# A change to a kernel

A Trainium2 kernel in Tile for eight cores. Each change is traced through the code before it is run; then its result is given, and at the end why.

## The inputs

From the reference program:

~~~python
kernel_name = 'mk_seq_preln_d1_jaxref_r4_55715e'
~~~

The reference program's inputs, by name, type and shape, before any split over the cores:

~~~text
L0_attn_x: bfloat16 [16, 512, 256]
L0_attn_ln0_w: bfloat16 [256]
L0_attn_ln0_b: bfloat16 [256]
L0_attn_ln1_w: bfloat16 [4, 256]
L0_attn_ln1_b: bfloat16 [4, 256]
L0_attn_ln2_w: bfloat16 [4, 256]
L0_attn_ln2_b: bfloat16 [4, 256]
L0_attn_time_decay: bfloat16 [4, 256]
L0_attn_time_first: bfloat16 [4, 256]
L0_attn_tmk: bfloat16 [4, 256]
L0_attn_tmv: bfloat16 [4, 256]
L0_attn_tmr: bfloat16 [4, 256]
L0_attn_Wk: bfloat16 [4, 256, 256]
L0_attn_Wv: bfloat16 [4, 256, 256]
L0_attn_Wr: bfloat16 [4, 256, 256]
L0_attn_Wo: bfloat16 [4, 256, 256]
L0_attn_cmk: bfloat16 [4, 256]
L0_attn_cmr: bfloat16 [4, 256]
L0_attn_Wck: bfloat16 [4, 1024, 256]
L0_attn_Wcv: bfloat16 [4, 256, 1024]
L0_attn_Wcr: bfloat16 [4, 256, 256]
L0_ffn_Wc: bfloat16 [256, 32, 4]
L0_ffn_bc: bfloat16 [32, 4]
L0_ffn_W1: bfloat16 [32, 4, 256, 32]
L0_ffn_b1: bfloat16 [32, 4, 32]
L0_ffn_W2: bfloat16 [32, 4, 256, 32]
L0_ffn_b2: bfloat16 [32, 4, 256]
~~~

## The kernel

This version passes the check below.

~~~python
from concourse import mybir
import concourse.bass as bass
F32 = mybir.dt.float32
BF = mybir.dt.bfloat16
F16 = mybir.dt.float16
A = mybir.AluOpType
AF = mybir.ActivationFunctionType
L, T, C, FF, NB = 4, 512, 256, 1024, 2
EPS = 1e-5
P0 = -12000.0
BIG = 1e30
LN16 = 2.772588722239781
RMIN = -36.0
def input_shard_spec():
    return {"L0_attn_x": (("core_a", "core_b", "hbm"), None, None)}
def kernel(tc, ins, outs):
    from contextlib import ExitStack
    with ExitStack() as st:
        _build(tc, ins, outs, st)
def _build(tc, ins, outs, st):
    nc = tc.nc
    v, g, s, pe = nc.vector, nc.gpsimd, nc.scalar, nc.tensor
    out = outs[0]
    ins = {k: a[tuple(slice(None) for _ in a.shape)] for k, a in ins.items()}
    out = out[:, :, :]
    X = {k[len("L0_attn_"):]: a for k, a in ins.items() if k.startswith("L0_attn_")}
    M = {k[len("L0_ffn_"):]: a for k, a in ins.items() if k.startswith("L0_ffn_")}
    cst = st.enter_context(tc.sbuf_pool(name="cst", bufs=1))
    wk = st.enter_context(tc.sbuf_pool(name="wk", bufs=2))
    psA = st.enter_context(tc.psum_pool(name="psA", bufs=4))
    psF = st.enter_context(tc.psum_pool(name="psF", bufs=4))
    def pa(dt=F32, name="pa"):
        return psA.tile([128, 512 if dt is F32 else 1024], dt, name=name, tag="pa")
    def pf(dt=F32, name="pf"):
        return psF.tile([128, 512 if dt is F32 else 1024], dt, name=name, tag="pf")
    s.preload_act_table_set("natural_log_exp_and_others")
    x0 = [cst.tile([128, 4, C], BF, name=f"x0_{b}") for b in range(NB)]
    for b in range(NB):
        nc.sync.dma_start(out=x0[b][:], in_=X["x"][b].rearrange("(i p) c -> p i c", p=128))
    lnw0 = cst.tile([128, C], BF, name="lnw0")
    lnb0 = cst.tile([128, C], BF, name="lnb0")
    nc.scalar.dma_start(out=lnw0[:], in_=X["ln0_w"].partition_broadcast(128))
    nc.scalar.dma_start(out=lnb0[:], in_=X["ln0_b"].partition_broadcast(128))
    PN = ["ln1_w", "ln1_b", "ln2_w", "ln2_b", "time_decay", "time_first", "tmk", "tmv", "tmr", "cmk", "cmr"]
    prow = cst.tile([44, C], BF, name="prow")
    for i, n in enumerate(PN):
        nc.scalar.dma_start(out=prow[4 * i:4 * i + 4, :], in_=X[n])
    WS = (("Wk", 256, 256), ("Wv", 256, 256), ("Wr", 256, 256), ("Wo", 256, 256), ("Wck", 1024, 256), ("Wcr", 256, 256),
          ("Wcv", 256, 1024))
    W = {}
    def load_layer(l):
        for n, rows, cols in WS:
            t = wk.tile([128, cols // 128, rows], BF, name="w" + n, tag="w" + n, bufs=2)
            W[n, l] = t
            nc.sync.dma_start_transpose(out=t[:], in_=X[n][l])
    def w_(n, l, kt, lo, hi):
        return W[n, l][:, kt, lo:hi]
    load_layer(0)
    load_layer(1)
    w1 = cst.tile([128, 2, 128, 32], BF, name="w1")
    for dh in range(2):
        nc.sync.dma_start(out=w1[:, dh], in_=M["W1"].rearrange("e s (p h) f -> h p (e s) f", h=2)[dh])
    w2 = wk.tile([128, 32, 8, 32], BF, name="w2", tag="w2", bufs=1)
    for e4 in range(4):
        nc.sync.dma_start(out=w2[32 * e4:32 * e4 + 32],
                          in_=M["W2"].rearrange("e s (p h) f -> s p e h f", h=8)[e4])
    w2t = cst.tile([128, 32, 256], BF, name="w2t")
    wc = cst.tile([128, 2, 128], BF, name="wc")
    nc.sync.dma_start(out=wc[:], in_=M["Wc"].rearrange("(h p) e s -> p h (e s)", p=128))
    b2n = cst.tile([128, 256], BF, name="b2n")
    nc.sync.dma_start(out=b2n[:], in_=M["b2"].rearrange("e s d -> (e s) d"))
    b2p = cst.tile([128, 8, 32], BF, name="b2p")
    g.tensor_copy(b2p[:], b2n[:].rearrange("p (q k) -> p k q", k=8))
    LB = cst.tile([3, 128], BF, name="LB")
    RT = cst.tile([3, 512], BF, name="RT")
    tief = cst.tile([1, 512], F32, name="tief")
    tieh = cst.tile([1, 512], BF, name="tieh")
    tiel = cst.tile([1, 512], BF, name="tiel")
    g.memset(LB[:], 1.0)
    nc.sync.dma_start(out=LB[0:1], in_=M["bc"].rearrange("e s -> (e s)").unsqueeze(0))
    g.iota(tief[:].rearrange("p (a b) -> p a b", b=32), pattern=[[0, 16], [1, 32]], base=0, channel_multiplier=0,
           allow_small_or_imprecise_dtypes=True)
    g.tensor_scalar(tief[:], tief[:], 1e-6 / 31.0, 0.0, A.mult, A.add)
    g.tensor_copy(tieh[:], tief[:])
    g.tensor_tensor(tiel[:], tief[:], tieh[:], A.subtract)
    g.memset(RT[:], 1.0)
    nc.sync.dma_start(out=RT[1:2], in_=tieh[:])
    nc.sync.dma_start(out=RT[2:3], in_=tiel[:])
    def ident(dt, val, name):
        t = cst.tile([128, 128], dt, name=name)
        g.memset(t[:], 0.0)
        g.affine_select(out=t[:], in_=t[:], compare_op=A.not_equal, fill=val, base=0, pattern=[[-1, 128]],
                        channel_multiplier=1)
        return t
    idb = ident(BF, 1.0, "idb")
    idp = ident(F16, 1.0, "idp")
    idn = ident(F16, -1.0, "idn")
    gm = cst.tile([128, 4], F32, name="gm")
    g.memset(gm[:], 1.0)
    g.affine_select(out=gm[:], in_=gm[:], compare_op=A.is_ge, fill=0.0, base=0, pattern=[[-32, 4]], channel_multiplier=1)
    g.affine_select(out=gm[:], in_=gm[:], compare_op=A.is_ge, fill=0.0, base=31, pattern=[[32, 4]], channel_multiplier=-1)
    ln16 = cst.tile([128, 1], F32, name="ln16")
    g.memset(ln16[:], LN16)
    one = cst.tile([128, 1], F32, name="one")
    g.memset(one[:], 1.0)
    nhalf = cst.tile([128, 8], F32, name="nhalf")
    g.memset(nhalf[:], -0.5)
    b1n = cst.tile([32, 128], BF, name="b1n")
    nc.sync.dma_start(out=b1n[:], in_=M["b1"].rearrange("e s f -> (e s f)").rearrange("(j q) -> j q", q=128))
    b1p = pf(BF)
    pe.transpose(b1p[:, 0:32], b1n[:], idb[0:32, 0:32])
    b1T = cst.tile([128, 32], F32, name="b1T")
    v.tensor_copy(b1T[:], b1p[:, 0:32])
    gneg = cst.tile([128, 4], F32, name="gneg")
    g.tensor_scalar(gneg[:], gm[:], BIG, -BIG, A.mult, A.add)
    B1X = cst.tile([128, 32, 4, 16], BF, name="B1X")
    for e in range(4):
        bq = cst.tile([128, 32], F32, name="bq", tag=f"bq{e}")
        g.tensor_scalar(bq[:], b1T[:], gm[:, e:e + 1], gneg[:, e:e + 1], A.mult, A.add)
        g.tensor_copy(B1X[:, :, e, :], bq[:].unsqueeze(2).to_broadcast([128, 32, 16]))
    pps = pf(BF)
    for ct in range(2):
        pe.transpose(pps[:, ct * 64:ct * 64 + 44], prow[:, ct * 128:ct * 128 + 128], idb[0:44, 0:44])
    prm = cst.tile([128, 2, 44], F32, name="prm")
    v.tensor_copy(prm[:], pps[:, 0:128].rearrange("p (a b) -> p a b", b=64)[:, :, 0:44])
    def par(n, l, ct):
        i = PN.index(n) * 4 + l
        return prm[:, ct, i:i + 1]
    prm2 = cst.tile([128, 2, 20], F32, name="prm2")
    v.tensor_scalar(prm2[:], prm[:, :, 24:44], -1.0, 1.0, A.mult, A.add)
    wdec = cst.tile([128, 2, 4], F32, name="wdec")
    s.activation(wdec[:], prm[:, :, 16:20], AF.Exp)
    v.tensor_scalar(wdec[:], wdec[:], -1.0, None, A.mult)
    def par1m(n, l, ct):
        i = (PN.index(n) - 6) * 4 + l
        return prm2[:, ct, i:i + 1]
    xr = [cst.tile([128, 4, C], F32, name=f"xr{b}") for b in range(NB)]
    hA = [cst.tile([128, 2, 513], F16, name=f"hA{b}") for b in range(NB)]
    hF = [cst.tile([128, 2, 513], F16, name=f"hF{b}") for b in range(NB)]
    ppT = [[cst.tile([128, 513], F16, name=f"pp{b}{o}") for o in range(2)] for b in range(NB)]
    aaT = [[cst.tile([128, 513], F16, name=f"aa{b}{o}") for o in range(2)] for b in range(NB)]
    bbT = [[cst.tile([128, 513], F16, name=f"bb{b}{o}") for o in range(2)] for b in range(NB)]
    for b in range(NB):
        g.memset(hA[b][:, :, 0:1], 0.0)
        g.memset(hF[b][:, :, 0:1], 0.0)
        for o in range(2):
            g.memset(ppT[b][o][:, 0:1], P0)
            g.memset(aaT[b][o][:, 0:1], 0.0)
            g.memset(bbT[b][o][:, 0:1], 0.0)
    def stats(src, b):
        st6 = wk.tile([128, 4, 6], F32, name="st6", tag=f"st6{b}")
        mv = wk.tile([128, 4, 2], F32, name="mv", tag=f"mv{b}")
        for i in range(4):
            v.bn_stats(st6[:, i, :], src[:, i, :])
            v.bn_aggr(mv[:, i, :], st6[:, i, :])
        ve = wk.tile([128, 4], F32, name="ve", tag=f"ve{b}")
        rs = wk.tile([128, 4], F32, name="rs", tag=f"rs{b}")
        g.tensor_scalar(ve[:], mv[:, :, 1], 1.0, EPS, A.mult, A.add)
        g.tensor_tensor(rs[:], ve[:], nhalf[:, 0:4], A.pow)
        return mv, rs
    def norm16(src, b):
        mv, rs = stats(src, b)
        z = wk.tile([128, 4, C], F16, name="z", tag=f"z{b}", bufs=1)
        for i in range(4):
            v.tensor_scalar(z[:, i, :], src[:, i, :], mv[:, i, 0:1], rs[:, i:i + 1], A.subtract, A.mult)
        return z
    def to_cm(z, pool):
        pz = pool(F16)
        pzv = pz[:].rearrange("p (c t) -> p c t", c=2)
        for ct in range(2):
            for i in range(4):
                pe.transpose(pzv[:, ct, i * 128:(i + 1) * 128], z[:, i, ct * 128:(ct + 1) * 128], idp[:])
        return pzv
    def ln_cm(src, b, h, wn, bn, l, pool):
        z = norm16(src, b)
        pz = to_cm(z, pool)
        for ct in range(2):
            s.activation(h[:, ct, 1:513], pz[:, ct, :], AF.Identity, scale=par(wn, l, ct), bias=par(bn, l, ct))
    def mix(h, b, n, l, tag):
        xk = wk.tile([128, 2, T], F16, name="xk", tag=f"xk{tag}{b}", bufs=1)
        for ct in range(2):
            ga = wk.tile([128, T], F16, name="ga", tag="ga")
            gb = wk.tile([128, T], F16, name="gb", tag="gb")
            g.tensor_scalar(ga[:], h[:, ct, 0:512], par1m(n, l, ct), 0.0, A.mult, A.add)
            v.tensor_scalar(gb[:], h[:, ct, 1:513], par(n, l, ct), None, A.mult)
            v.tensor_tensor(xk[:, ct, :], ga[:], gb[:], A.add)
        return xk
    def init(b):
        mv, rs = stats(x0[b], b)
        t1 = wk.tile([128, 4], F32, name="t1i", tag=f"t1i{b}")
        t2 = wk.tile([128, 4], F32, name="t2i", tag=f"t2i{b}")
        cb = wk.tile([128, 4], F32, name="cbi", tag=f"cbi{b}")
        g.tensor_tensor(t1[:], rs[:], rs[:], A.mult)
        g.tensor_tensor(t1[:], t1[:], mv[:, :, 1], A.mult)
        g.tensor_scalar(t1[:], t1[:], 1.0, EPS, A.mult, A.add)
        g.tensor_tensor(t2[:], t1[:], nhalf[:, 0:4], A.pow)
        g.tensor_tensor(cb[:], t2[:], rs[:], A.mult)
        y = wk.tile([128, 4, C], F32, name="yi", tag="yi", bufs=1)
        for i in range(4):
            v.tensor_scalar(y[:, i, :], x0[b][:, i, :], mv[:, i, 0:1], cb[:, i:i + 1], A.subtract, A.mult)
        v.tensor_tensor(y[:], y[:], lnw0[:].unsqueeze(1).to_broadcast([128, 4, C]), A.mult)
        v.tensor_tensor(xr[b][:], y[:], lnb0[:].unsqueeze(1).to_broadcast([128, 4, C]), A.add)
    def attn(b, l):
        h = hA[b]
        ln_cm(xr[b], b, h, "ln1_w", "ln1_b", l, pa)
        yield
        xk = mix(h, b, "tmk", l, "k")
        yield
        xv = mix(h, b, "tmv", l, "v")
        yield
        xrr = mix(h, b, "tmr", l, "r")
        rw = wk.tile([128, 2, T], F16, name="rw", tag=f"rw{b}", bufs=1)
        yield
        def proj(n, xx, ot):
            p = pa()
            for ct in range(2):
                pe.matmul(p[:], w_(n, l, ct, ot * 128, ot * 128 + 128), xx[:, ct, :], start=(ct == 0), stop=(ct == 1))
            return p
        for ot in range(2):
            pp, aa, bb = ppT[b][ot], aaT[b][ot], bbT[b][ot]
            wd = wdec[:, ot, l:l + 1]
            kp = proj("Wk", xk, ot)
            v.tensor_tensor_scan(pp[:, 1:513], wd.to_broadcast([128, 512]), kp[:], P0, A.add, A.max)
            yield
            pe.matmul(kp[:], idn[:], pp[:, 1:513], start=False, stop=True, skip_group_check=True)
            e2b = wk.tile([128, T], F16, name="e2b", tag=f"e2b{b}", bufs=1)
            s.activation(e2b[:], kp[:], AF.Exp)
            r1 = pa()
            pe.matmul(r1[:], idp[:], pp[:, 0:512], start=True, stop=False)
            pe.matmul(r1[:], idn[:], pp[:, 1:513], start=False, stop=True)
            e1b = wk.tile([128, T], F32, name="e1b", tag=f"e1b{b}", bufs=1)
            s.activation(e1b[:], r1[:], AF.Exp, bias=wd)
            vp = proj("Wv", xv, ot)
            v16 = wk.tile([128, T], F16, name="v16", tag=f"v16{b}", bufs=1)
            s.activation(v16[:], vp[:], AF.Copy)
            yield
            v.tensor_tensor_scan(bb[:, 1:512], e1b[:, 0:511], e2b[:, 0:511], 0.0, A.mult, A.add)
            e2v = wk.tile([128, T], F16, name="e2v", tag=f"e2v{b}", bufs=1)
            v.tensor_tensor(e2v[:], e2b[:], v16[:], A.mult)
            pe.matmul(kp[:], idp[:], pp[:, 1:513], start=False, stop=False, skip_group_check=True)
            pe.matmul(kp[:], idn[:], pp[:, 0:512], start=False, stop=True, skip_group_check=True)
            y16 = wk.tile([128, T], F16, name="y16", tag=f"t1{b}", bufs=1)
            v.tensor_scalar(y16[:], kp[:], par("time_first", l, ot), 0.0, A.add, A.max)
            pe.matmul(kp[:], idn[:], y16[:], start=False, stop=True, skip_group_check=True)
            E1 = wk.tile([128, T], F16, name="E1", tag=f"E1{b}", bufs=1)
            E2 = wk.tile([128, T], F16, name="E2", tag=f"E2{b}", bufs=1)
            s.activation(E1[:], y16[:], AF.Exp, scale=-1.0)
            s.activation(E2[:], kp[:], AF.Exp, bias=par("time_first", l, ot))
            yield
            v.tensor_tensor_scan(aa[:, 1:512], e1b[:, 0:511], e2v[:, 0:511], 0.0, A.mult, A.add)
            rp = proj("Wr", xrr, ot)
            er = wk.tile([128, T], F32, name="er", tag=f"er{b}", bufs=1)
            v.tensor_scalar(er[:], rp[:], RMIN, None, A.max)
            s.activation(er[:], er[:], AF.Exp, scale=-1.0)
            yield
            t3 = wk.tile([128, T], F16, name="t3", tag=f"t3{b}", bufs=1)
            v.tensor_tensor(t3[:], E1[:], bb[:, 0:512], A.mult)
            dn = pa()
            pe.matmul(dn[:], idp[:], t3[:], start=True, stop=False)
            pe.matmul(dn[:], idp[:], E2[:], start=False, stop=True)
            zz = wk.tile([128, T], F32, name="zz", tag=f"zz{b}", bufs=1)
            v.scalar_tensor_tensor(zz[:], er[:], 1.0, dn[:], A.add, A.mult)
            s.activation(zz[:], zz[:], AF.Ln)
            gg = wk.tile([128, T], F16, name="gg", tag=f"gg{b}", bufs=1)
            s.activation(gg[:], zz[:], AF.Exp, scale=-1.0)
            yield
            t1 = wk.tile([128, T], F16, name="t1", tag=f"t1{b}", bufs=1)
            t2 = wk.tile([128, T], F16, name="t2", tag=f"t2{b}", bufs=1)
            g.tensor_tensor(t2[:], E2[:], v16[:], A.mult)
            v.tensor_tensor(t1[:], E1[:], aa[:, 0:512], A.mult)
            v.tensor_tensor(t1[:], t1[:], t2[:], A.add)
            v.tensor_tensor(rw[:, ot, :], t1[:], gg[:], A.mult)
            yield
        for hh in range(2):
            po = pa()
            for ii in range(2):
                i = hh * 2 + ii
                for ot in range(2):
                    pe.matmul(po[:, ii * 256:ii * 256 + 256], rw[:, ot, i * 128:i * 128 + 128], w_("Wo", l, ot, 0, 256),
                              start=(ot == 0), stop=(ot == 1))
            xs = xr[b][:, 2 * hh:2 * hh + 2, :]
            v.tensor_tensor(xs, xs, po[:].rearrange("p (a c) -> p a c", a=2), A.add)
        yield
    def ffn(b, l):
        h = hF[b]
        ln_cm(xr[b], b, h, "ln2_w", "ln2_b", l, pf)
        yield
        xk = mix(h, b, "cmk", l, "k")
        yield
        xrr = mix(h, b, "cmr", l, "r")
        yield
        kf = wk.tile([128, 8, T], F16, name="kf", tag=f"kf{b}", bufs=1)
        for ft in range(8):
            p = pf()
            for ct in range(2):
                pe.matmul(p[:], w_("Wck", l, ct, ft * 128, ft * 128 + 128), xk[:, ct, :], start=(ct == 0), stop=(ct == 1))
            rl = wk.tile([128, T], F16, name="rl", tag="rl")
            s.activation(rl[:], p[:], AF.Relu, scale=0.25)
            (g if ft % 2 else v).tensor_tensor(kf[:, ft, :], rl[:], rl[:], A.mult)
            if ft % 2:
                yield
        sg = wk.tile([128, 4, C], F16, name="sg", tag=f"rw{b}", bufs=1)
        for hh in range(2):
            p = pf()
            for ii in range(2):
                i = hh * 2 + ii
                for ct in range(2):
                    pe.matmul(p[:, ii * 256:ii * 256 + 256], xrr[:, ct, i * 128:i * 128 + 128], w_("Wcr", l, ct, 0, 256),
                              start=(ct == 0), stop=(ct == 1))
            er = wk.tile([128, T], F32, name="erf", tag=f"er{b}", bufs=1)
            v.tensor_scalar(er[:], p[:], RMIN, None, A.max)
            s.activation(er[:], er[:], AF.Exp, scale=-1.0)
            s.activation(er[:], er[:], AF.Ln, bias=one[:])
            s.activation(sg[:, 2 * hh:2 * hh + 2, :].rearrange("p a c -> p (a c)"), er[:], AF.Exp, scale=-1.0, bias=ln16[:])
            yield
        for hh in range(2):
            p = pf()
            for ii in range(2):
                i = hh * 2 + ii
                for ft in range(8):
                    pe.matmul(p[:, ii * 256:ii * 256 + 256], kf[:, ft, i * 128:i * 128 + 128], w_("Wcv", l, ft, 0, 256),
                              start=(ft == 0), stop=(ft == 7))
            gt = wk.tile([128, 2, C], F32, name="gt", tag=f"zz{b}", bufs=1)
            v.tensor_tensor(gt[:], sg[:, 2 * hh:2 * hh + 2, :], p[:].rearrange("p (a c) -> p a c", a=2), A.mult)
            xs = xr[b][:, 2 * hh:2 * hh + 2, :]
            g.tensor_tensor(xs, xs, gt[:], A.add)
            yield
    def moe(b):
        x1 = xr[b]
        v.tensor_tensor(x1[:], x1[:], x0[b][:], A.add)
        n16 = norm16(x1, b)
        pz = to_cm(n16, pa)
        nT = wk.tile([128, 2, T], F16, name="nT", tag="xkk0", bufs=1)
        s.activation(nT[:], pz, AF.Copy)
        yield
        lg = pa()
        for ct in range(2):
            pe.matmul(lg[:], wc[:, ct, :], nT[:, ct, :], start=(ct == 0), stop=False)
        pe.matmul(lg[:], LB[:], RT[:], start=False, stop=True)
        mx = wk.tile([128, 16], F32, name="mx", tag="mx")
        lgv = lg[:].rearrange("p (n t) -> p n t", t=32)
        v.tensor_reduce(mx[:], lgv, mybir.AxisListType.X, A.max)
        pT = wk.tile([128, 16, 32], F16, name="pT", tag="xkv0", bufs=1)
        v.tensor_tensor(pT[:], lgv, mx[:].unsqueeze(2).to_broadcast([128, 16, 32]), A.is_equal)
        yield
        pq = pa(F16)
        for i in range(4):
            pe.transpose(pq[:, i * 128:i * 128 + 128], pT[:, 4 * i:4 * i + 4, :].rearrange("p a b -> p (a b)"), idp[:])
        bd = wk.tile([128, 4, 4, 128], F16, name="bd", tag="yi", bufs=1)
        for k in range(4):
            v.tensor_scalar(bd[:, :, k, :], pq[:, 0:512].rearrange("p (i e) -> p i e", i=4), gm[:, k:k + 1], None, A.mult)
        yield
        P16 = wk.tile([128, 2, 128, 16], F16, name="P16", tag=f"kf{b}", bufs=1)
        for i in range(4):
            for dh in range(2):
                p = pa()
                pe.matmul(p[:], n16[:, i, :].rearrange("p (m h) -> p h m", h=2)[:, dh, :],
                          bd[:, i].rearrange("p k e -> p (k e)"), start=True, stop=True)
                o = P16[:, dh, :, 4 * i:4 * i + 4].rearrange("p e k -> p k e")
                src = p[:].rearrange("p (k e) -> p k e", k=4)
                if dh:
                    s.activation(o, src, AF.Copy)
                else:
                    v.tensor_copy(o, src)
            yield
        inr = wk.tile([128, 32, 64], F16, name="inr", tag="yi", bufs=1)
        for jb in range(4):
            p = pa()
            pe.matmul(p[:], idb[:], B1X[:, jb * 8:jb * 8 + 8].rearrange("p j e n -> p (j e n)"), start=True, stop=False,
                      skip_group_check=True)
            for jj in range(8):
                j = jb * 8 + jj
                o = p[:, jj * 64:jj * 64 + 64]
                for dh in range(2):
                    pe.matmul(o, w1[:, dh, 4 * j:4 * j + 4, :].rearrange("p e f -> p (e f)"), P16[:, dh, 4 * j:4 * j + 4, :].rearrange("p e n -> p (e n)"),
                              start=False, stop=(dh == 1), skip_group_check=True)
            s.activation(inr[:, jb * 8:jb * 8 + 8, :].rearrange("p a b -> p (a b)"), p[:], AF.Relu)
            yield
        RT16 = wk.tile([128, 2, 128, 16], F16, name="RT16", tag="RT16", bufs=1)
        for jb in range(4):
            for dh in range(2):
                p = pa()
                for jj in range(8):
                    j = jb * 8 + jj
                    pe.matmul(p[:, jj * 64:jj * 64 + 64], w2t[:, j, dh * 128:dh * 128 + 128], inr[:, j, :],
                              start=True, stop=True)
                o = RT16[:, dh, jb * 32:jb * 32 + 32, :].rearrange("p a b -> p (a b)")
                if dh:
                    s.activation(o, p[:], AF.Copy)
                else:
                    v.tensor_copy(o, p[:])
            yield
        R16 = wk.tile([128, 16, 256], F16, name="R16", tag=f"kf{b}", bufs=1)
        for q in range(4):
            p = pa(F16)
            for n in range(4):
                for dh in range(2):
                    pe.transpose(p[:, n * 256 + dh * 128:n * 256 + dh * 128 + 128], RT16[:, dh, :, q * 4 + n], idp[:])
            o = R16[:, q * 4:q * 4 + 4, :].rearrange("p a b -> p (a b)")
            if q % 2:
                s.activation(o, p[:], AF.Copy)
            else:
                v.tensor_copy(o, p[:])
            yield
        mine = wk.tile([128, 4, C], BF, name="mine", tag=f"xkr{b}", bufs=1)
        for i in range(4):
            p = pa()
            po = p[:, 0:256]
            pe.matmul(po, pT[:, 4 * i:4 * i + 4, :].rearrange("p a b -> p (a b)"), b2p[:].rearrange("p a b -> p (a b)"),
                      start=True, stop=True, skip_group_check=True)
            for n in range(4):
                pe.matmul(p[32 * n:32 * n + 32, 0:256], pT[:, 4 * i + n, :], R16[:, 4 * i + n, :],
                          start=False, stop=True, skip_group_check=True, tile_position=(0, 32 * n))
            v.tensor_tensor(mine[:, i, :].rearrange("p (q k) -> p q k", k=8), x1[:, i, :].rearrange("p (q k) -> p q k", k=8),
                            po.rearrange("p (k q) -> p q k", k=8), A.add)
        yield
        every = wk.tile([128, 8, 1024], BF, name="every", tag="w2", bufs=1)
        with tc.collective(replica_groups=[list(range(8))], shared_outs=[every[:]], sems=1) as cc:
            (recv,) = cc.sems
            cc.remote_dma_broadcast_einops(every[:], mine[:].rearrange("p a c -> p (a c)"), remote_sem=recv,
                                           repeat="R p f -> S p R f")
            cc.wait_inc(recv, 16, acquire=[every[:]])
        for r in range(8):
            nc.sync.dma_start(out=out[2 * r + b].rearrange("(i p) c -> p i c", p=128),
                              in_=every[:, r, :].rearrange("p (i c) -> p i c", i=4))
        yield
    def prog(b):
        init(b)
        yield
        for l in range(L):
            yield from attn(b, l)
            yield from ffn(b, l)
            if b == 1 and l < 2:
                load_layer(l + 2)
        yield from moe(b)
    def w2prep():
        for q in range(4):
            v.transpose(w2t[:, q * 8:q * 8 + 8, :].rearrange("p a b -> p (a b)"),
                        w2[:, q * 8:q * 8 + 8].rearrange("p a b c -> p (a b c)"))
    pr = [prog(0), prog(1)]
    LAG = 17
    done = [False, False]
    step = 0
    while not all(done):
        for b in range(NB):
            if b == 1 and step < LAG:
                continue
            if not done[b]:
                try:
                    next(pr[b])
                except StopIteration:
                    done[b] = True
        step += 1
        if step == 60:
            w2prep()
~~~

## The check

Each version is built for the chip and then run in the instruction-level simulator with its race detector on. The run must end, and the outputs must be finite and agree with the reference within bounds. A version can fail by a data race, a semaphore race, a deadlock, NaN or inf, wrong values, a read of memory that it has not written, or a refusal by the build. The simulator fills memory that was never written with NaN and refuses most reads of bytes that still belong to an earlier tile. Tile gives a tile its slot at its first write; tiles of one tag take their slots in the order in which the code first writes them, while other ready work may be reordered; a deadlock over slots is found when the kernel is built.

## Change 1, to the kernel above

~~~diff
--- before.py
+++ after.py
@@ -35,57 +35,96 @@
         return psF.tile([128, 512 if dt is F32 else 1024], dt, name=name, tag="pf")
     s.preload_act_table_set("natural_log_exp_and_others")
     x0 = [cst.tile([128, 4, C], BF, name=f"x0_{b}") for b in range(NB)]
+    lnw0 = cst.tile([128, C], BF, name="lnw0")
+    lnb0 = cst.tile([128, C], BF, name="lnb0")
+    PN = ["ln1_w", "ln1_b", "ln2_w", "ln2_b", "time_decay", "time_first", "tmk", "tmv", "tmr", "cmk", "cmr"]
+    prow = cst.tile([44, C], BF, name="prow")
+    WS = {"Wk": (256, 256), "Wv": (256, 256), "Wr": (256, 256), "Wo": (256, 256), "Wck": (1024, 256),
+          "Wcr": (256, 256), "Wcv": (256, 1024)}
+    MIXN = {"Wk": "tmk", "Wv": "tmv", "Wr": "tmr", "Wcr": "cmr"}
+    W, FT = {}, {}
+    def load_w(n, l):
+        rows, cols = WS[n]
+        t = wk.tile([128, cols // 128, rows], BF, name="w" + n, tag="raw" if n in MIXN else "w" + n,
+                    bufs=4 if n in MIXN else 2)
+        W[n, l] = t
+        nc.sync.dma_start_transpose(out=t[:], in_=X[n][l])
     for b in range(NB):
         nc.sync.dma_start(out=x0[b][:], in_=X["x"][b].rearrange("(i p) c -> p i c", p=128))
-    lnw0 = cst.tile([128, C], BF, name="lnw0")
-    lnb0 = cst.tile([128, C], BF, name="lnb0")
-    nc.scalar.dma_start(out=lnw0[:], in_=X["ln0_w"].partition_broadcast(128))
-    nc.scalar.dma_start(out=lnb0[:], in_=X["ln0_b"].partition_broadcast(128))
-    PN = ["ln1_w", "ln1_b", "ln2_w", "ln2_b", "time_decay", "time_first", "tmk", "tmv", "tmr", "cmk", "cmr"]
-    prow = cst.tile([44, C], BF, name="prow")
-    for i, n in enumerate(PN):
-        nc.scalar.dma_start(out=prow[4 * i:4 * i + 4, :], in_=X[n])
-    WS = (("Wk", 256, 256), ("Wv", 256, 256), ("Wr", 256, 256), ("Wo", 256, 256), ("Wck", 1024, 256), ("Wcr", 256, 256),
-          ("Wcv", 256, 1024))
-    W = {}
-    def load_layer(l):
-        for n, rows, cols in WS:
-            t = wk.tile([128, cols // 128, rows], BF, name="w" + n, tag="w" + n, bufs=2)
-            W[n, l] = t
-            nc.sync.dma_start_transpose(out=t[:], in_=X[n][l])
+        if b == 0:
+            for i, n in enumerate(PN):
+                nc.scalar.dma_start(out=prow[4 * i:4 * i + 4, :], in_=X[n])
+            nc.scalar.dma_start(out=lnw0[:], in_=X["ln0_w"].partition_broadcast(128))
+            nc.scalar.dma_start(out=lnb0[:], in_=X["ln0_b"].partition_broadcast(128))
+            for n in ("Wk", "Wv", "Wr"):
+                load_w(n, 0)
+    for n in ("Wo", "Wcr", "Wck", "Wcv"):
+        load_w(n, 0)
     def w_(n, l, kt, lo, hi):
         return W[n, l][:, kt, lo:hi]
-    load_layer(0)
-    load_layer(1)
+    def fold(n, l, engs):
+        ft_ = "fA" if n in ("Wk", "Wv") else "fB"
+        if n in ("Wk", "Wr"):
+            FT[ft_] = wk.tile([128, 2, 2, 2, 256], F16, name=ft_, tag=ft_, bufs=2)
+        t = FT[ft_][:, 0 if n in ("Wk", "Wr") else 1]
+        raw = W[n, l]
+        k = 0
+        for ab, pr_ in ((0, par), (1, par1m)):
+            for ct in range(2):
+                e = engs[k % len(engs)]
+                k += 1
+                sc = pr_(MIXN[n], l, ct)
+                if e is s:
+                    s.activation(t[:, ab, ct, :], raw[:, ct, :], AF.Copy, scale=sc)
+                else:
+                    e.tensor_scalar(t[:, ab, ct, :], raw[:, ct, :], sc, 0.0, A.mult, A.add)
+        W[n, l] = t
     w1 = cst.tile([128, 2, 128, 32], BF, name="w1")
-    for dh in range(2):
-        nc.sync.dma_start(out=w1[:, dh], in_=M["W1"].rearrange("e s (p h) f -> h p (e s) f", h=2)[dh])
-    w2 = wk.tile([128, 32, 8, 32], BF, name="w2", tag="w2", bufs=1)
-    for e4 in range(4):
-        nc.sync.dma_start(out=w2[32 * e4:32 * e4 + 32],
-                          in_=M["W2"].rearrange("e s (p h) f -> s p e h f", h=8)[e4])
     w2t = cst.tile([128, 32, 256], BF, name="w2t")
     wc = cst.tile([128, 2, 128], BF, name="wc")
-    nc.sync.dma_start(out=wc[:], in_=M["Wc"].rearrange("(h p) e s -> p h (e s)", p=128))
     b2n = cst.tile([128, 256], BF, name="b2n")
-    nc.sync.dma_start(out=b2n[:], in_=M["b2"].rearrange("e s d -> (e s) d"))
     b2p = cst.tile([128, 8, 32], BF, name="b2p")
-    g.tensor_copy(b2p[:], b2n[:].rearrange("p (q k) -> p k q", k=8))
     LB = cst.tile([3, 128], BF, name="LB")
     RT = cst.tile([3, 512], BF, name="RT")
-    tief = cst.tile([1, 512], F32, name="tief")
-    tieh = cst.tile([1, 512], BF, name="tieh")
-    tiel = cst.tile([1, 512], BF, name="tiel")
-    g.memset(LB[:], 1.0)
-    nc.sync.dma_start(out=LB[0:1], in_=M["bc"].rearrange("e s -> (e s)").unsqueeze(0))
-    g.iota(tief[:].rearrange("p (a b) -> p a b", b=32), pattern=[[0, 16], [1, 32]], base=0, channel_multiplier=0,
-           allow_small_or_imprecise_dtypes=True)
-    g.tensor_scalar(tief[:], tief[:], 1e-6 / 31.0, 0.0, A.mult, A.add)
-    g.tensor_copy(tieh[:], tief[:])
-    g.tensor_tensor(tiel[:], tief[:], tieh[:], A.subtract)
-    g.memset(RT[:], 1.0)
-    nc.sync.dma_start(out=RT[1:2], in_=tieh[:])
-    nc.sync.dma_start(out=RT[2:3], in_=tiel[:])
+    b1n = cst.tile([32, 128], BF, name="b1n")
+    b1T = cst.tile([128, 32], F32, name="b1T")
+    B1X = cst.tile([128, 32, 4, 16], BF, name="B1X")
+    def moe_loads():
+        for dh in range(2):
+            nc.sync.dma_start(out=w1[:, dh], in_=M["W1"].rearrange("e s (p h) f -> h p (e s) f", h=2)[dh])
+        nc.sync.dma_start(out=wc[:], in_=M["Wc"].rearrange("(h p) e s -> p h (e s)", p=128))
+        nc.sync.dma_start(out=b2n[:], in_=M["b2"].rearrange("e s d -> (e s) d"))
+        nc.sync.dma_start(out=b1n[:], in_=M["b1"].rearrange("e s f -> (e s f)").rearrange("(j q) -> j q", q=128))
+        g.tensor_copy(b2p[:], b2n[:].rearrange("p (q k) -> p k q", k=8))
+    def moe_w2(q):
+        w2 = wk.tile([128, 8, 8, 32], BF, name="w2", tag="yi", bufs=1)
+        for e4 in range(4):
+            nc.sync.dma_start(out=w2[32 * e4:32 * e4 + 32],
+                              in_=M["W2"][8 * q:8 * q + 8].rearrange("e s (p h) f -> s p e h f", h=8)[e4])
+        v.transpose(w2t[:, q * 8:q * 8 + 8, :].rearrange("p a b -> p (a b)"), w2[:].rearrange("p a b c -> p (a b c)"))
+    def moe_consts():
+        tief = wk.tile([1, 512], F32, name="tief", tag="yi", bufs=1)
+        tieh = wk.tile([1, 512], BF, name="tieh", tag="ga", bufs=2)
+        tiel = wk.tile([1, 512], BF, name="tiel", tag="gb", bufs=2)
+        g.memset(LB[:], 1.0)
+        nc.sync.dma_start(out=LB[0:1], in_=M["bc"].rearrange("e s -> (e s)").unsqueeze(0))
+        g.iota(tief[:].rearrange("p (a b) -> p a b", b=32), pattern=[[0, 16], [1, 32]], base=0, channel_multiplier=0,
+               allow_small_or_imprecise_dtypes=True)
+        g.tensor_scalar(tief[:], tief[:], 1e-6 / 31.0, 0.0, A.mult, A.add)
+        g.tensor_copy(tieh[:], tief[:])
+        g.tensor_tensor(tiel[:], tief[:], tieh[:], A.subtract)
+        g.memset(RT[:], 1.0)
+        nc.sync.dma_start(out=RT[1:2], in_=tieh[:])
+        nc.sync.dma_start(out=RT[2:3], in_=tiel[:])
+        b1p = pf(BF)
+        pe.transpose(b1p[:, 0:32], b1n[:], idb[0:32, 0:32])
+        v.tensor_copy(b1T[:], b1p[:, 0:32])
+        gneg = cst.tile([128, 4], F32, name="gneg")
+        g.tensor_scalar(gneg[:], gm[:], BIG, -BIG, A.mult, A.add)
+        for e in range(4):
+            bq = cst.tile([128, 32], F32, name="bq", tag=f"bq{e}")
+            g.tensor_scalar(bq[:], b1T[:], gm[:, e:e + 1], gneg[:, e:e + 1], A.mult, A.add)
+            g.tensor_copy(B1X[:, :, e, :], bq[:].unsqueeze(2).to_broadcast([128, 32, 16]))
     def ident(dt, val, name):
         t = cst.tile([128, 128], dt, name=name)
         g.memset(t[:], 0.0)
@@ -103,21 +142,10 @@
     g.memset(ln16[:], LN16)
     one = cst.tile([128, 1], F32, name="one")
     g.memset(one[:], 1.0)
-    nhalf = cst.tile([128, 8], F32, name="nhalf")
-    g.memset(nhalf[:], -0.5)
-    b1n = cst.tile([32, 128], BF, name="b1n")
-    nc.sync.dma_start(out=b1n[:], in_=M["b1"].rearrange("e s f -> (e s f)").rearrange("(j q) -> j q", q=128))
-    b1p = pf(BF)
-    pe.transpose(b1p[:, 0:32], b1n[:], idb[0:32, 0:32])
-    b1T = cst.tile([128, 32], F32, name="b1T")
-    v.tensor_copy(b1T[:], b1p[:, 0:32])
-    gneg = cst.tile([128, 4], F32, name="gneg")
-    g.tensor_scalar(gneg[:], gm[:], BIG, -BIG, A.mult, A.add)
-    B1X = cst.tile([128, 32, 4, 16], BF, name="B1X")
-    for e in range(4):
-        bq = cst.tile([128, 32], F32, name="bq", tag=f"bq{e}")
-        g.tensor_scalar(bq[:], b1T[:], gm[:, e:e + 1], gneg[:, e:e + 1], A.mult, A.add)
-        g.tensor_copy(B1X[:, :, e, :], bq[:].unsqueeze(2).to_broadcast([128, 32, 16]))
+    epsc = cst.tile([128, 1], F32, name="epsc")
+    g.memset(epsc[:], EPS)
+    rmn = cst.tile([128, 1], F32, name="rmn")
+    g.memset(rmn[:], -RMIN)
     pps = pf(BF)
     for ct in range(2):
         pe.transpose(pps[:, ct * 64:ct * 64 + 44], prow[:, ct * 128:ct * 128 + 128], idb[0:44, 0:44])
@@ -153,10 +181,9 @@
         for i in range(4):
             v.bn_stats(st6[:, i, :], src[:, i, :])
             v.bn_aggr(mv[:, i, :], st6[:, i, :])
-        ve = wk.tile([128, 4], F32, name="ve", tag=f"ve{b}")
         rs = wk.tile([128, 4], F32, name="rs", tag=f"rs{b}")
-        g.tensor_scalar(ve[:], mv[:, :, 1], 1.0, EPS, A.mult, A.add)
-        g.tensor_tensor(rs[:], ve[:], nhalf[:, 0:4], A.pow)
+        s.activation(rs[:], mv[:, :, 1], AF.Ln, bias=epsc[:])
+        s.activation(rs[:], rs[:], AF.Exp, scale=-0.5)
         return mv, rs
     def norm16(src, b):
         mv, rs = stats(src, b)
@@ -192,8 +219,8 @@
         cb = wk.tile([128, 4], F32, name="cbi", tag=f"cbi{b}")
         g.tensor_tensor(t1[:], rs[:], rs[:], A.mult)
         g.tensor_tensor(t1[:], t1[:], mv[:, :, 1], A.mult)
-        g.tensor_scalar(t1[:], t1[:], 1.0, EPS, A.mult, A.add)
-        g.tensor_tensor(t2[:], t1[:], nhalf[:, 0:4], A.pow)
+        s.activation(t1[:], t1[:], AF.Ln, bias=epsc[:])
+        s.activation(t2[:], t1[:], AF.Exp, scale=-0.5)
         g.tensor_tensor(cb[:], t2[:], rs[:], A.mult)
         y = wk.tile([128, 4, C], F32, name="yi", tag="yi", bufs=1)
         for i in range(4):
@@ -204,68 +231,66 @@
         h = hA[b]
         ln_cm(xr[b], b, h, "ln1_w", "ln1_b", l, pa)
         yield
-        xk = mix(h, b, "tmk", l, "k")
-        yield
-        xv = mix(h, b, "tmv", l, "v")
-        yield
-        xrr = mix(h, b, "tmr", l, "r")
         rw = wk.tile([128, 2, T], F16, name="rw", tag=f"rw{b}", bufs=1)
         yield
-        def proj(n, xx, ot):
+        def proj(n, ot):
             p = pa()
-            for ct in range(2):
-                pe.matmul(p[:], w_(n, l, ct, ot * 128, ot * 128 + 128), xx[:, ct, :], start=(ct == 0), stop=(ct == 1))
+            f = W[n, l]
+            for ab in range(2):
+                for ct in range(2):
+                    pe.matmul(p[:], f[:, ab, ct, ot * 128:ot * 128 + 128], h[:, ct, 1 - ab:513 - ab],
+                              start=(ab + ct == 0), stop=(ab + ct == 2))
             return p
         for ot in range(2):
             pp, aa, bb = ppT[b][ot], aaT[b][ot], bbT[b][ot]
             wd = wdec[:, ot, l:l + 1]
-            kp = proj("Wk", xk, ot)
+            kp = proj("Wk", ot)
             v.tensor_tensor_scan(pp[:, 1:513], wd.to_broadcast([128, 512]), kp[:], P0, A.add, A.max)
             yield
             pe.matmul(kp[:], idn[:], pp[:, 1:513], start=False, stop=True, skip_group_check=True)
-            e2b = wk.tile([128, T], F16, name="e2b", tag=f"e2b{b}", bufs=1)
+            e2b = wk.tile([128, T], F16, name="e2b", tag=f"e2b{b}", bufs=2)
             s.activation(e2b[:], kp[:], AF.Exp)
             r1 = pa()
             pe.matmul(r1[:], idp[:], pp[:, 0:512], start=True, stop=False)
             pe.matmul(r1[:], idn[:], pp[:, 1:513], start=False, stop=True)
-            e1b = wk.tile([128, T], F32, name="e1b", tag=f"e1b{b}", bufs=1)
+            e1b = wk.tile([128, T], F32, name="e1b", tag=f"e1b{b}", bufs=2)
             s.activation(e1b[:], r1[:], AF.Exp, bias=wd)
-            vp = proj("Wv", xv, ot)
-            v16 = wk.tile([128, T], F16, name="v16", tag=f"v16{b}", bufs=1)
+            vp = proj("Wv", ot)
+            v16 = wk.tile([128, T], F16, name="v16", tag=f"v16{b}", bufs=2)
             s.activation(v16[:], vp[:], AF.Copy)
             yield
             v.tensor_tensor_scan(bb[:, 1:512], e1b[:, 0:511], e2b[:, 0:511], 0.0, A.mult, A.add)
-            e2v = wk.tile([128, T], F16, name="e2v", tag=f"e2v{b}", bufs=1)
+            e2v = wk.tile([128, T], F16, name="e2v", tag=f"e2v{b}", bufs=2)
             v.tensor_tensor(e2v[:], e2b[:], v16[:], A.mult)
             pe.matmul(kp[:], idp[:], pp[:, 1:513], start=False, stop=False, skip_group_check=True)
             pe.matmul(kp[:], idn[:], pp[:, 0:512], start=False, stop=True, skip_group_check=True)
-            y16 = wk.tile([128, T], F16, name="y16", tag=f"t1{b}", bufs=1)
-            v.tensor_scalar(y16[:], kp[:], par("time_first", l, ot), 0.0, A.add, A.max)
+            y16 = wk.tile([128, T], F16, name="y16", tag=f"t1{b}", bufs=2)
+            s.activation(y16[:], kp[:], AF.Relu, bias=par("time_first", l, ot))
             pe.matmul(kp[:], idn[:], y16[:], start=False, stop=True, skip_group_check=True)
-            E1 = wk.tile([128, T], F16, name="E1", tag=f"E1{b}", bufs=1)
-            E2 = wk.tile([128, T], F16, name="E2", tag=f"E2{b}", bufs=1)
+            E1 = wk.tile([128, T], F16, name="E1", tag=f"E1{b}", bufs=2)
+            E2 = wk.tile([128, T], F16, name="E2", tag=f"E2{b}", bufs=2)
             s.activation(E1[:], y16[:], AF.Exp, scale=-1.0)
             s.activation(E2[:], kp[:], AF.Exp, bias=par("time_first", l, ot))
             yield
             v.tensor_tensor_scan(aa[:, 1:512], e1b[:, 0:511], e2v[:, 0:511], 0.0, A.mult, A.add)
-            rp = proj("Wr", xrr, ot)
-            er = wk.tile([128, T], F32, name="er", tag=f"er{b}", bufs=1)
-            v.tensor_scalar(er[:], rp[:], RMIN, None, A.max)
-            s.activation(er[:], er[:], AF.Exp, scale=-1.0)
-            yield
-            t3 = wk.tile([128, T], F16, name="t3", tag=f"t3{b}", bufs=1)
+            rp = proj("Wr", ot)
+            er = wk.tile([128, T], F32, name="er", tag=f"er{b}", bufs=2)
+            s.activation(er[:], rp[:], AF.Relu, bias=rmn[:])
+            s.activation(er[:], er[:], AF.Exp, scale=-1.0, bias=rmn[:])
+            yield
+            t3 = wk.tile([128, T], F16, name="t3", tag=f"e2b{b}", bufs=2)
             v.tensor_tensor(t3[:], E1[:], bb[:, 0:512], A.mult)
             dn = pa()
             pe.matmul(dn[:], idp[:], t3[:], start=True, stop=False)
             pe.matmul(dn[:], idp[:], E2[:], start=False, stop=True)
-            zz = wk.tile([128, T], F32, name="zz", tag=f"zz{b}", bufs=1)
+            zz = er
             v.scalar_tensor_tensor(zz[:], er[:], 1.0, dn[:], A.add, A.mult)
             s.activation(zz[:], zz[:], AF.Ln)
-            gg = wk.tile([128, T], F16, name="gg", tag=f"gg{b}", bufs=1)
+            gg = wk.tile([128, T], F16, name="gg", tag=f"t1{b}", bufs=2)
             s.activation(gg[:], zz[:], AF.Exp, scale=-1.0)
             yield
-            t1 = wk.tile([128, T], F16, name="t1", tag=f"t1{b}", bufs=1)
-            t2 = wk.tile([128, T], F16, name="t2", tag=f"t2{b}", bufs=1)
+            t1 = E1
+            t2 = wk.tile([128, T], F16, name="t2", tag=f"t2{b}", bufs=2)
             g.tensor_tensor(t2[:], E2[:], v16[:], A.mult)
             v.tensor_tensor(t1[:], E1[:], aa[:, 0:512], A.mult)
             v.tensor_tensor(t1[:], t1[:], t2[:], A.add)
@@ -281,13 +306,11 @@
             xs = xr[b][:, 2 * hh:2 * hh + 2, :]
             v.tensor_tensor(xs, xs, po[:].rearrange("p (a c) -> p a c", a=2), A.add)
         yield
-    def ffn(b, l):
+    def ffn(b, l, folds):
         h = hF[b]
         ln_cm(xr[b], b, h, "ln2_w", "ln2_b", l, pf)
         yield
         xk = mix(h, b, "cmk", l, "k")
-        yield
-        xrr = mix(h, b, "cmr", l, "r")
         yield
         kf = wk.tile([128, 8, T], F16, name="kf", tag=f"kf{b}", bufs=1)
         for ft in range(8):
@@ -296,20 +319,24 @@
                 pe.matmul(p[:], w_("Wck", l, ct, ft * 128, ft * 128 + 128), xk[:, ct, :], start=(ct == 0), stop=(ct == 1))
             rl = wk.tile([128, T], F16, name="rl", tag="rl")
             s.activation(rl[:], p[:], AF.Relu, scale=0.25)
-            (g if ft % 2 else v).tensor_tensor(kf[:, ft, :], rl[:], rl[:], A.mult)
+            (v if ft in (0, 3, 6) else g).tensor_tensor(kf[:, ft, :], rl[:], rl[:], A.mult)
             if ft % 2:
+                if folds:
+                    fold(("Wk", "Wv", "Wr", "Wcr")[ft // 2], l + 1, (g,))
                 yield
         sg = wk.tile([128, 4, C], F16, name="sg", tag=f"rw{b}", bufs=1)
         for hh in range(2):
             p = pf()
             for ii in range(2):
                 i = hh * 2 + ii
-                for ct in range(2):
-                    pe.matmul(p[:, ii * 256:ii * 256 + 256], xrr[:, ct, i * 128:i * 128 + 128], w_("Wcr", l, ct, 0, 256),
-                              start=(ct == 0), stop=(ct == 1))
-            er = wk.tile([128, T], F32, name="erf", tag=f"er{b}", bufs=1)
-            v.tensor_scalar(er[:], p[:], RMIN, None, A.max)
-            s.activation(er[:], er[:], AF.Exp, scale=-1.0)
+                f = W["Wcr", l]
+                for ab in range(2):
+                    for ct in range(2):
+                        pe.matmul(p[:, ii * 256:ii * 256 + 256], h[:, ct, i * 128 + 1 - ab:i * 128 + 129 - ab],
+                                  f[:, ab, ct, :], start=(ab + ct == 0), stop=(ab + ct == 2))
+            er = wk.tile([128, T], F32, name="erf", tag=f"er{b}", bufs=2)
+            s.activation(er[:], p[:], AF.Relu, bias=rmn[:])
+            s.activation(er[:], er[:], AF.Exp, scale=-1.0, bias=rmn[:])
             s.activation(er[:], er[:], AF.Ln, bias=one[:])
             s.activation(sg[:, 2 * hh:2 * hh + 2, :].rearrange("p a c -> p (a c)"), er[:], AF.Exp, scale=-1.0, bias=ln16[:])
             yield
@@ -320,7 +347,7 @@
                 for ft in range(8):
                     pe.matmul(p[:, ii * 256:ii * 256 + 256], kf[:, ft, i * 128:i * 128 + 128], w_("Wcv", l, ft, 0, 256),
                               start=(ft == 0), stop=(ft == 7))
-            gt = wk.tile([128, 2, C], F32, name="gt", tag=f"zz{b}", bufs=1)
+            gt = wk.tile([128, 2, C], F32, name="gt", tag=f"e1b{b}", bufs=2)
             v.tensor_tensor(gt[:], sg[:, 2 * hh:2 * hh + 2, :], p[:].rearrange("p (a c) -> p a c", a=2), A.mult)
             xs = xr[b][:, 2 * hh:2 * hh + 2, :]
             g.tensor_tensor(xs, xs, gt[:], A.add)
@@ -330,7 +357,7 @@
         v.tensor_tensor(x1[:], x1[:], x0[b][:], A.add)
         n16 = norm16(x1, b)
         pz = to_cm(n16, pa)
-        nT = wk.tile([128, 2, T], F16, name="nT", tag="xkk0", bufs=1)
+        nT = wk.tile([128, 2, T], F16, name="nT", tag=f"xkk{b}", bufs=1)
         s.activation(nT[:], pz, AF.Copy)
         yield
         lg = pa()
@@ -340,7 +367,7 @@
         mx = wk.tile([128, 16], F32, name="mx", tag="mx")
         lgv = lg[:].rearrange("p (n t) -> p n t", t=32)
         v.tensor_reduce(mx[:], lgv, mybir.AxisListType.X, A.max)
-        pT = wk.tile([128, 16, 32], F16, name="pT", tag="xkv0", bufs=1)
+        pT = wk.tile([128, 16, 32], F16, name="pT", tag=f"pT{b}", bufs=1)
         v.tensor_tensor(pT[:], lgv, mx[:].unsqueeze(2).to_broadcast([128, 16, 32]), A.is_equal)
         yield
         pq = pa(F16)
@@ -376,7 +403,7 @@
                               start=False, stop=(dh == 1), skip_group_check=True)
             s.activation(inr[:, jb * 8:jb * 8 + 8, :].rearrange("p a b -> p (a b)"), p[:], AF.Relu)
             yield
-        RT16 = wk.tile([128, 2, 128, 16], F16, name="RT16", tag="RT16", bufs=1)
+        RT16 = [wk.tile([128, 128, 16], F16, name=f"RT16{dh}", tag=("fA", "fB")[dh], bufs=2) for dh in range(2)]
         for jb in range(4):
             for dh in range(2):
                 p = pa()
@@ -384,7 +411,7 @@
                     j = jb * 8 + jj
                     pe.matmul(p[:, jj * 64:jj * 64 + 64], w2t[:, j, dh * 128:dh * 128 + 128], inr[:, j, :],
                               start=True, stop=True)
-                o = RT16[:, dh, jb * 32:jb * 32 + 32, :].rearrange("p a b -> p (a b)")
+                o = RT16[dh][:, jb * 32:jb * 32 + 32, :].rearrange("p a b -> p (a b)")
                 if dh:
                     s.activation(o, p[:], AF.Copy)
                 else:
@@ -395,50 +422,61 @@
             p = pa(F16)
             for n in range(4):
                 for dh in range(2):
-                    pe.transpose(p[:, n * 256 + dh * 128:n * 256 + dh * 128 + 128], RT16[:, dh, :, q * 4 + n], idp[:])
+                    pe.transpose(p[:, n * 256 + dh * 128:n * 256 + dh * 128 + 128], RT16[dh][:, :, q * 4 + n], idp[:])
             o = R16[:, q * 4:q * 4 + 4, :].rearrange("p a b -> p (a b)")
             if q % 2:
                 s.activation(o, p[:], AF.Copy)
             else:
                 v.tensor_copy(o, p[:])
             yield
-        mine = wk.tile([128, 4, C], BF, name="mine", tag=f"xkr{b}", bufs=1)
-        for i in range(4):
-            p = pa()
-            po = p[:, 0:256]
-            pe.matmul(po, pT[:, 4 * i:4 * i + 4, :].rearrange("p a b -> p (a b)"), b2p[:].rearrange("p a b -> p (a b)"),
-                      start=True, stop=True, skip_group_check=True)
-            for n in range(4):
-                pe.matmul(p[32 * n:32 * n + 32, 0:256], pT[:, 4 * i + n, :], R16[:, 4 * i + n, :],
-                          start=False, stop=True, skip_group_check=True, tile_position=(0, 32 * n))
-            v.tensor_tensor(mine[:, i, :].rearrange("p (q k) -> p q k", k=8), x1[:, i, :].rearrange("p (q k) -> p q k", k=8),
-                            po.rearrange("p (k q) -> p q k", k=8), A.add)
-        yield
-        every = wk.tile([128, 8, 1024], BF, name="every", tag="w2", bufs=1)
-        with tc.collective(replica_groups=[list(range(8))], shared_outs=[every[:]], sems=1) as cc:
-            (recv,) = cc.sems
-            cc.remote_dma_broadcast_einops(every[:], mine[:].rearrange("p a c -> p (a c)"), remote_sem=recv,
-                                           repeat="R p f -> S p R f")
-            cc.wait_inc(recv, 16, acquire=[every[:]])
-        for r in range(8):
-            nc.sync.dma_start(out=out[2 * r + b].rearrange("(i p) c -> p i c", p=128),
-                              in_=every[:, r, :].rearrange("p (i c) -> p i c", i=4))
+        mine = wk.tile([128, 4, C], BF, name="mine", tag=f"xkk{b}", bufs=1)
+        every = [wk.tile([128, 8, C], BF, name="every", tag="wWck" if i % 2 else "wWcv", bufs=2) for i in range(4)]
+        with tc.collective(replica_groups=[list(range(8))], shared_outs=[e_[:] for e_ in every], sems=4) as cc:
+            for i in range(4):
+                p = pa()
+                po = p[:, 0:256]
+                pe.matmul(po, pT[:, 4 * i:4 * i + 4, :].rearrange("p a b -> p (a b)"),
+                          b2p[:].rearrange("p a b -> p (a b)"), start=True, stop=True, skip_group_check=True)
+                for n in range(4):
+                    pe.matmul(p[32 * n:32 * n + 32, 0:256], pT[:, 4 * i + n, :], R16[:, 4 * i + n, :],
+                              start=False, stop=True, skip_group_check=True, tile_position=(0, 32 * n))
+                v.tensor_tensor(mine[:, i, :].rearrange("p (q k) -> p q k", k=8),
+                                x1[:, i, :].rearrange("p (q k) -> p q k", k=8),
+                                po.rearrange("p (k q) -> p q k", k=8), A.add)
+                cc.remote_dma_broadcast_einops(every[i][:], mine[:, i, :], remote_sem=cc.sems[i],
+                                               repeat="R p f -> S p R f")
+            for i in range(4):
+                cc.wait_inc(cc.sems[i], 16, acquire=[every[i][:]])
+        for i in range(4):
+            nc.sync.dma_start(out=out.rearrange("(r b) (i p) c -> b i p r c", b=2, p=128)[b, i], in_=every[i][:])
         yield
     def prog(b):
         init(b)
         yield
         for l in range(L):
             yield from attn(b, l)
-            yield from ffn(b, l)
+            if b == 0 and l + 1 < L:
+                for n in ("Wk", "Wv", "Wr", "Wcr"):
+                    load_w(n, l + 1)
+                for n in ("Wo", "Wck", "Wcv"):
+                    load_w(n, l + 1)
+            yield
+            if b == 0 and l == 0:
+                moe_loads()
             if b == 1 and l < 2:
-                load_layer(l + 2)
+                moe_w2(2 * l)
+            yield from ffn(b, l, b == 0 and l + 1 < L)
+            if b == 1 and l < 2:
+                moe_w2(2 * l + 1)
+            if b == 1 and l == 2:
+                moe_consts()
         yield from moe(b)
-    def w2prep():
-        for q in range(4):
-            v.transpose(w2t[:, q * 8:q * 8 + 8, :].rearrange("p a b -> p (a b)"),
-                        w2[:, q * 8:q * 8 + 8].rearrange("p a b c -> p (a b c)"))
+    fold("Wk", 0, (v, g, s))
+    fold("Wv", 0, (g, v, s))
+    fold("Wr", 0, (g,))
+    fold("Wcr", 0, (g,))
     pr = [prog(0), prog(1)]
-    LAG = 17
+    LAG = 12
     done = [False, False]
     step = 0
     while not all(done):
@@ -451,5 +489,3 @@
                 except StopIteration:
                     done[b] = True
         step += 1
-        if step == 60:
-            w2prep()
~~~

### Trace

1. The hunks in order.
- Loads: `load_w` replaces `load_layer`. Tag `raw` (4 slots) holds Wk, Wv, Wr and Wcr; Wo, Wck and Wcv keep 2 slots each.
- `fold` writes F16 tiles `fA`/`fB` (2 slots each).
- MoE loads move into `moe_loads`, `moe_w2` and `moe_consts`, which use tags `yi`, `ga` and `gb`.
- `nhalf` goes; `epsc` and `rmn` come. rsqrt becomes Ln then Exp.
- `attn`: mixes are dropped, `proj` takes four matmuls, most work tags get bufs=2, `zz = er`, `t1 = E1`.
- `ffn`: folds for the next layer; Wcr is read from the folded tile.
- `moe`: nT and mine in `xkk{b}`, pT in `pT{b}`, RT16 split over `fA`/`fB`, four `every` tiles in `wWck`/`wWcv`, four semaphores.
- `prog`: new order and one extra yield; LAG is 12.

2. Folding algebra. The old mix was par1m·h[0:512] + par·h[1:513]. `fold` puts par at ab=0 and par1m at ab=1. `proj` reads `h[:, ct, 1 - ab:513 - ab]`, so ab=0 reads 1:513 and ab=1 reads 0:512. Column 0 is memset to 0.0. The scale is per input channel, which is the partition of `raw[:, ct, :]`.

3. Accumulation flags. The trips (ab,ct) are (0,0),(0,1),(1,0),(1,1), with sums 0,1,1,2. Start is true only on the first and stop only on the last. In `ffn` two such groups share a bank one after the other. The Trainium skill on PSUM says a first matmul clears bits, not data, so the finished ii=0 half survives. Closed.

4. Names. `fold` names `par` and `par1m` before their definitions, but its first call is after them. `moe_consts` uses `idb` and `gm`, which exist by its call. No `nhalf`, `Wcr` mix or `w2prep` use remains. `epsc` and `rmn` are memset before `stats` runs.

5. Step counts. `attn` yields 2 + 12 + 1 = 15, prog 1, `ffn` 1+1+4+2+2 = 10, so 26 per layer after the init yield. Core program 0 makes call n at step n-1; program 1 makes call m at step m+11. For b=0, l=0: `load_w` of layer 1 is in call 17, `moe_loads` in 18, folds in calls 20 to 23. Each layer adds 26.

6. Do `fA`/`fB` slots come free? Layer 2 folds are at steps 45 to 48. Layer 0's last reads by b=1 are Wcr in calls 24 and 25, steps 35 and 36. Every later layer repeats this with 26 added. `raw`: layer 2 loads at step 42, after the layer 1 folds at steps 19 to 22. Wck/Wcv: layer 2 loads at 42, layer 0's last b=1 read is call 27, step 38. No waiting tile has its predecessor's reader coded after it.

7. Tag `yi`, one slot. Writers in order: yi b=0 (step 0), yi b=1 (12), w2 quarters at b=1 calls 18, 28, 44, 54, steps 29, 39, 55, 65, then tief at call 80, step 91. In `moe(0)`, bd is written in call 108 (step 107), inr in calls 113 to 116 and read through call 120 (step 119). In `moe(1)`, bd is written in call 108, step 119. Do these collide? In one step b=0 is advanced first, so inr's last reads are coded before bd of b=1. inr of b=1 comes at step 124, after its own bd reads at 123. The order closes exactly, with no step to spare.

8. Who fills the MoE constants before use? w1, wc, b2n, b1n come at step 17. w2t quarters q = 0,1,2,3 are finished by step 65 and read from step 116. LB, RT, B1X are written at step 91 and first read at steps 106 and 112. The rearrange of `M["W2"][8 * q:8 * q + 8]` yields the same block as the old `w2[:, q*8:q*8+8]`.

9. Shared tags in `attn`. `e2b{b}` runs e2b, t3, e2b, t3; the second e2b needs the first one's reads (bb scan, e2v), coded earlier. `t1{b}` runs y16, gg, y16, gg likewise. `zz = er` overwrites in place elementwise, with er from SBUF and dn the only PSUM tensor. `t1 = E1` overwrites E1 after t3 has read it. `gt` and `e1b` are both 2048 bytes.

10. Arithmetic. Relu(r+36), then Exp(-x+36), equals exp(-max(r,-36)). y16 = Relu(kp + tf) matches add-then-max. Exp(-0.5·Ln(var+eps)) is the old power; the skill page on ScalarE gives exp 165 ULP at worst, about 2e-5, below the F16 rounding of `z`. Folded weights in F16 round about as the F16 mix did. The argmax over logits could be sensitive to a near tie, but the F16 activations already carry a larger error.

11. Operand legality. GpSimd folds read and write SBUF only; y16 and er leave PSUM through ScalarE. `s.activation(..., AF.Copy, scale=sc)` takes a per-partition scale; the skill page on ScalarE allows scale as a pointer operand. The builder's own rule for Copy is unseen.

12. Space, since much became bufs=2. cst comes to about 76,900 bytes: w1 and w2t 32,768, pp/aa/bb about 12,670, xr 8,192, hA/hF 8,320, the rest about 15,000. wk: weights and folds 38,912; yi, ga, gb 8,192; z, xkk, rw 12,288; e2b, v16, e2v, t1, E1, E2, t2 28,672; e1b and er 16,384; kf 16,384; rl, pT, stats about 5,000; together near 126,000. The sum is near 202,800 against about 212,800 usable. It fits.

13. MoE end. RT16[dh] is 128·16·2 = 4096 bytes, the size of fA. RT16 of b=0 (step 116) takes layer 2's slot, and that of b=1 (step 128) takes layer 3's, all read by then. `mine` follows nT in `xkk{b}`, whose only reads are the lg matmuls.

14. `every`: 8·256·2 = 4096 bytes, equal to Wck and Wcv. b=0 needs two slots of each tag, so layers 2 and 3 must be finished by b=1: its `ffn(1,3)` ends at call 105, step 116, and the collective of b=0 is in call 125, step 124. The b=1 collective at step 136 follows the output DMAs of b=0. Each broadcast i has its own `cc.sems[i]` and its own wait of 16, as the single one had, so no wait counts another broadcast's increments. The DMA for i reads `mine[:, i, :]`, disjoint from the next writes.

15. Output map. `(r b)` gives index 2r+b, `[b, i]` leaves p r c = [128, 8, 256], the shape of `every[i]`.

16. One open place: matmuls and a vector add now sit inside `with tc.collective`. Whether the builder accepts compute there is not in the printed lines. The four PSUM tiles are each drained inside the block, so no slot cycle follows from it.

17. Weighing. No certain fault is found. The riskiest accesses are the `every` tiles in the weight slots, closed by step 116 before step 124, and bd of b=1 in `yi`, closed by b=0 going first at step 119. Left over are builder rules for the collective block and Copy with a pointer scale. The forecast is a pass.

Verdict before the run: it passes the check (chance of passing: 75 in 100).

### Result

The version passed the check.

## Why change 1 passed

A near version deadlocked:

~~~text
concourse.bass_interp.DeadlockException: Deadlock detected!
Tile pT_3202 (needed by I-3203, InstTensorTensor from kernel.py::368) is waiting for a slot of tag 'pT' (without tag= or offset=, a tile's tag is its name) of pool 'wk' (bufs=1); all of that tag's slots are held by pT_2833.
If the tiles on a line above must be live at the same time, raise bufs= for their tag or give some of them another tag.
Core 0, ins I-3225, InstMatmult from kernel.py::372 deadlocked waiting for instruction I-3203, InstTensorTensor from kernel.py::368 to complete in instruction I-3225
[cut]
~~~

From that version to this one (the hunks that bear on the fault; 6 others are left out):

~~~diff
--- before.py
+++ after.py
@@ -365,5 +368,5 @@
         lgv = lg[:].rearrange("p (n t) -> p n t", t=32)
         v.tensor_reduce(mx[:], lgv, mybir.AxisListType.X, A.max)
-        pT = wk.tile([128, 16, 32], F16, name="pT", tag=f"pT", bufs=1)
+        pT = wk.tile([128, 16, 32], F16, name="pT", tag=f"pT{b}", bufs=1)
         v.tensor_tensor(pT[:], lgv, mx[:].unsqueeze(2).to_broadcast([128, 16, 32]), A.is_equal)
         yield
~~~

The change cuts `LAG` from 17 to 12, and `pT{b}` keeps that legal. `moe(0)` writes pT in call 107 (step 106) and reads it last at step 124, in the `mine` matmuls. `moe(1)` writes its own pT at step 118. With one slot under tag `pT`, the second write waits for a reader coded six steps later; the near run names exactly this: pT_3202, needed by I-3203, waits while pT_2833 holds the slot, and the matmult I-3225 waits for I-3203.

The cycle likely closes through psA. Tiles of a tag are first written in code order, and `pq` of b=1 (step 119) precedes the `pa` tiles of b=0's last matmuls, which alone release pT_2833.

In the passing kernel both halves shared `xkv0`, also with one slot. With `LAG = 17` the second pT came 17 steps after the first and b=0's last read 18 after. `pq` of b=1 also fell in that 18th step, where b=0 goes first, so b=0's `pa` tiles preceded it.

The rule is Tile's slot order, tied by the message to tag `pT`. Of the printed differing lines only the pT tag touches the named tiles; six hunks are not printed, and splitting just that line was not run.

The trace in hindsight. The forecast was right. One figure is false: step 10 calls 165 ULP the worst for exp, but that was measured over [1,2) only, and the tables reach a computed 187 ULP over [-10,10]. That is still about 2e-5, so the step's conclusion stands.

Steps 6, 7, 13 and 14 carry the pass: a shared slot is safe when its holder's last reader is coded before the next first write; the steps recount correctly. The gap is pT: step 1 lists `pT{b}`, yet no later step asks what two live pT tiles would do under one slot, although the lag of 12 makes them overlap from step 118 to 124.

Steps 11 and 16 rested on unseen builder rules (Copy with a pointer scale; compute inside `with tc.collective`); the pass settles both for the build, not for a chip. The build also shows that the tiles fit, as step 12 concluded, though not its exact total.

To carry over. When a change shortens the lag between two interleaved programs, recount for each one-slot tag they share whether the first program's last read is still coded before the second's first write, and whether a shared PSUM tag's order closes a cycle.
